# A change to a kernel

A Trainium2 kernel in raw Bass. Each change is traced through the code before it is run; then its result is given, and at the end why.

## The inputs

From the reference program:

~~~python
kernel_name = 'mk_adj_ffn_d1_adj_r2_86e5a4'
~~~

The reference program's inputs, by name, type and shape:

~~~text
x: float32 [512, 128]
adj: int32 [512, 512]
L0_gnn_h_neigh: float32 [512, 128]
L0_gnn_Wq: float32 [128, 128]
L0_gnn_bq: float32 [128]
L0_gnn_Wk: float32 [128, 128]
L0_gnn_bk: float32 [128]
L0_gnn_Wv: float32 [128, 128]
L0_gnn_bv: float32 [128]
L0_gnn_Wo: float32 [128, 128]
L0_gnn_bo: float32 [128]
L0_gnn_E: float32 [2, 128]
L0_ffn_Wr: float32 [128, 8]
L0_ffn_br: float32 [8]
L0_ffn_ln_g: float32 [8, 128]
L0_ffn_ln_b: float32 [8, 128]
L0_ffn_W1: float32 [8, 128, 512]
L0_ffn_b1: float32 [8, 512]
L0_ffn_W2: float32 [8, 512, 128]
L0_ffn_b2: float32 [8, 128]
~~~

## The kernel

This version passes the check below. Parts that the changes do not touch are left out, as marked.

~~~python
from contextlib import ExitStack
import concourse.bass as bass
from concourse import mybir
ALU = mybir.AluOpType
ACT = mybir.ActivationFunctionType
F32 = mybir.dt.float32
F32R = mybir.dt.float32r
BF16 = mybir.dt.bfloat16
I32 = mybir.dt.int32
U32 = mybir.dt.uint32
P = 128
EPS = 1e-5
MASKED = -1e9
LOWEST_MAX = -1e8
TINY = 1e-30
HEAD_ROWS = 32
PARTS = 2
def gnn_ffn_kernel(nc, x, adj, h_neigh, Wq, bq, Wk, bk, Wv, bv, Wo, bo, E, Wr, br, ln_g, ln_b, W1, b1, W2, b2, out):
    T, D = x.shape
    N = h_neigh.shape[0]
    NE, _, F = W1.shape
    NT, NI, FC = T // P, N // P, F // P
    DH = 16
    H = D // DH
    G = 4
    NG = H // G
    HT = 2
    NHALF = NT // HT
    TOK = HT * P
    NU = NHALF * NG
# ... lines 31 to 37 stand in the diff
    LEAD = NS_U + 6
    NP_RING = 2 * G
    NXE_RING = 3
    NH_RING = 8
    HALF_E = NE * FC
    C_E1, C_BK, C_BQ, NEARLY = 0, 1, 2, 3
    C_B1, C_G, C_B = NEARLY, NEARLY + NE * FC, NEARLY + NE * FC + NE
    NROWS = NE * FC + 2 * NE
    with ExitStack() as ctx:
        def sb(name, shape, dt):
            return ctx.enter_context(nc.sbuf_tensor(name, shape, dt))
        def sem(name):
            return ctx.enter_context(nc.semaphore(name))
        bank = [ctx.enter_context(nc.psum_tensor(f"bank{i}", [P, 512], F32)) for i in range(8)]
        S_BANK, X_BANK, O_BANK, MISC = [0, 1], [2, 3, 4], [5, 6], 7
        x_sb = sb("x_sb", [P, NT, D], F32)
# ... lines 54 to 56 left out
        wo_sb = sb("wo_sb", [P, D], F32)
        row_e1 = sb("row_e1", [1, D], F32)
        rows_qk = sb("rows_qk", [2, D], F32)
        rows = sb("rows", [NROWS, D], F32)
# ... lines 61 to 67 left out
        ident = sb("ident", [P, P], F32)
        identb = sb("identb", [P, P], BF16)
        pick_q = sb("pick_q", [P, PARTS, H, MAXROW], F32R)
        pick_k = sb("pick_k", [P, PARTS, H, MAXROW], F32R)
        warm = sb("warm", [P, 512], BF16)
        scrap = sb("scrap", [P, 1], F32)
        half_pow = sb("half_pow", [P, NT], F32)
        euler = sb("euler", [P, HT], F32)
        expert_no = sb("expert_no", [P, NE], F32)
# ... lines 77 to 80 left out
        xn1 = sb("xn1", [P, NT, D], F32)
        xb = sb("xb", [P, NT, D], F32)
        xn1T = sb("xn1T", [P, T], F32)
# ... lines 84 to 90 stand in the diff
        KA = sb("KA", [KROWS, H, N], F32R)
        Va = sb("Va", [P, NI, H, HEAD_ROWS], F32)
        maskb = sb("maskb", [P, NT, N], BF16)
        maskT = sb("maskT", [P, NI, T], BF16)
# ... lines 95 to 102 stand in the diff
        rden = sb("rden", [P, NU, HT * G], F32)
        o_nat = sb("o_nat", [P, NHALF, HT, H, DH], F32)
        o_natT = sb("o_natT", [P, NHALF, TOK], F32)
        x2 = sb("x2", [P, NT, D], F32)
        stats2 = sb("stats2", [P, NT, 6], F32)
        mv2 = sb("mv2", [P, NT, 2], F32)
        vw = sb("vw", [P, NT, 2], F32)
        rvw = sb("rvw", [P, NT, 2], F32)
        sw = sb("sw", [P, NT], F32)
        sdb = sb("sdb", [P, NT], F32)
        xn2 = sb("xn2", [P, NT, D], F32)
        xn2T = sb("xn2T", [P, NHALF, TOK], F32)
        logits = sb("logits", [P, NT, NE], F32)
# ... lines 116 to 122 left out
        wfirst = sb("wfirst", [P, NT, NE], F32)
        wsecond = sb("wsecond", [P, NT, NE], F32)
        wexp = sb("wexp", [P, NT, NE], F32)
# ... lines 126 to 132 stand in the diff
        in_hn, in_wo, in_rows, in_bc, in_adj = (sem(n) for n in ("in_hn", "in_wo", "in_rows", "in_bc", "in_adj"))
        in_x = [sem(f"in_x_{half}") for half in range(NHALF)]
        in_e1, in_bias_rows, in_wk, in_wq, in_wv = (sem(n) for n in ("in_e1", "in_bias_rows", "in_wk", "in_wq", "in_wv"))
        e1_ready, cols_early_ready, early_done = sem("e1_ready"), sem("cols_early_ready"), sem("early_done")
        wq_done, wk_done, wv_done, wqT_ready, wkT_ready, wvT_ready, khi_ready = (
            sem(n) for n in ("wq_done", "wk_done", "wv_done", "wqT_ready", "wkT_ready", "wvT_ready", "khi_ready"))
        va_const_ready, expert_no_ready, warm_ready, half_pow_ready = (
            sem(n) for n in ("va_const_ready", "expert_no_ready", "warm_ready", "half_pow_ready"))
        in_adj2, in_bc2 = sem("in_adj2"), sem("in_bc2")
        in_small, in_w1, in_w2 = sem("in_small"), [sem(f"in_w1_{e}") for e in range(NE)], [sem(f"in_w2_{e}") for e in range(NE)]
        ident_ready, pick_zero, pick_ready, const_ready, pool_step = sem("ident_ready"), sem("pick_zero"), sem("pick_ready"), sem("const_ready"), sem("pool_step")
        dve_step, act_step = sem("dve_step"), sem("act_step")
# ... lines 145 to 158 stand in the diff
        vw_ready, rvw_ready, xn2_ready, xn2T_done, xn2T_ready = (
            sem(n) for n in ("vw_ready", "rvw_ready", "xn2_ready", "xn2T_done", "xn2T_ready"))
        logits_done, gap_ready, egap_ready, wexp_ready, wexpT_done, wexpT_ready, b2_done, acc0_ready, logits_used = (
            sem(n) for n in ("logits_done", "gap_ready", "egap_ready", "wexp_ready", "wexpT_done", "wexpT_ready", "b2_done", "acc0_ready", "logits_used"))
        oT_used = sem("oT_used")
# ... lines 164 to 171 stand in the diff
        def tile_of(r):
            return r // 2 % HT, 2 * (r // (2 * HT)) + r % 2
        @block.sync
        def _(sp):
            sp.dma_start(x_sb[:, 0:HT, :], x[0:TOK, :].rearrange("(t p) d -> p t d", p=P)).then_inc(in_x[0], 16)
            sp.dma_start(w_sb[:, 1, :], Wk).then_inc(in_wk, 16)
            sp.dma_start(rows_qk[0:1, :], bk.rearrange("(a d) -> a d", a=1)).then_inc(in_bias_rows, 16)
            sp.dma_start(rows_qk[1:2, :], bq.rearrange("(a d) -> a d", a=1)).then_inc(in_bias_rows, 16)
            sp.dma_start(adj_sb[:, 0:HT, :], adj[0:TOK, :].rearrange("(t p) n -> p t n", p=P)).then_inc(in_adj, 16)
            sp.dma_start(w_sb[:, 2, :], Wv).then_inc(in_wv, 16)
            sp.dma_start(adj_sb[:, HT:NT, :], adj[TOK:T, :].rearrange("(t p) n -> p t n", p=P)).then_inc(in_adj2, 16)
            sp.dma_start(bv_bc[:], bv.partition_broadcast(P)).then_inc(in_bc, 16)
            sp.dma_start(wo_sb[:], Wo).then_inc(in_wo, 16)
            sp.dma_start(rows[0:NE * FC, :], b1.rearrange("e (c p) -> (e c) p", p=P)).then_inc(in_rows, 16)
            sp.dma_start(rows[NE * FC:NE * FC + NE, :], ln_g).then_inc(in_rows, 16)
# ... lines 187 to 197 stand in the diff
                sp.wait_ge(y_used, NE * (half + 1))
                sp.dma_start(out[half * TOK:(half + 1) * TOK, :].rearrange("(t p) d -> p t d", p=P),
                             acc[:, (NE - 1) % 2, half * HT:(half + 1) * HT, :]).then_inc(stored, 16)
            sp.wait_ge(stored, 16 * NHALF)
        @block.gpsimd
        def _(pool):
            steps = [0]
            def step(ins):
                steps[0] += 1
                ins.then_inc(pool_step, 1)
                pool.wait_ge(pool_step, steps[0])
            pool.dma_start(row_e1[:], E[1:2, :]).then_inc(in_e1, 16)
            step(pool.memset(ident[:], 0.0))
            pool.affine_select(out=ident[:], in_=ident[:], compare_op=ALU.not_equal, fill=1.0, base=0,
                               pattern=[[-1, P]], channel_multiplier=1).then_inc(ident_ready, 1)
            pool.memset(half_pow[:], -0.5)
# ... lines 214 to 217 left out
            def first_rstd(half):
                pool.wait_ge(const_ready, rest[0])
                pool.wait_ge(var1_ready, half + 1)
                pool.tensor_tensor(rstd[:, half * HT:(half + 1) * HT], var_eps[:, half * HT:(half + 1) * HT],
                                   half_pow[:, 0:HT], ALU.pow).then_inc(rstd1_ready, 1)
# ... lines 223 to 235 left out
            pool.memset(Va[:, :, :, DH:DH + 1], 1.0).then_inc(va_const_ready, 1)
# ... lines 237 to 240 left out
            for t in range(HT, NT):
                pool.tensor_scalar(maskb[:, t, :], adj_sb[:, t, :], 0.0, MASKED, ALU.is_equal, ALU.mult).then_inc(maskb2_ready, 1)
            pool.iota(expert_no[:], pattern=[[1, NE]], base=0, channel_multiplier=0,
# ... lines 244 to 249 left out
            for t in range(NT):
                last = pool.tensor_tensor(xb[:, t, :], x_sb[:, t, :], bo_bc[:], ALU.add)
            last.then_inc(xb_ready, 1)
            def w1_rest(e):
                pool.wait_ge(w1hi_ready, e + 1)
                pool.tensor_tensor(w1_part[:, e, 1, :], w1_sb[:, e, :], w1_part[:, e, 0, :].bitcast(F32),
                                   ALU.subtract).then_inc(w1part_ready, 1)
            for e in range(NE // 2):
                w1_rest(e)
# ... lines 259 to 266 stand in the diff
                    for e in range(NE // 2, NE):
# ... lines 268 to 274 stand in the diff
            pe.wait_ge(warm_ready, 1)
            keep_warm(WARM0)
            pe.wait_ge(ident_ready, 1)
            pe.wait_ge(in_hn, 16)
            for i in range(NI):
                last = pe.transpose(bank[2][:, i * P:(i + 1) * P], hn_sb[:, i, :], ident[:])
            last.then_inc(hT_done, 1)
            pe.wait_ge(in_e1, 16)
            pe.transpose(bank[MISC][:, C_E1:C_E1 + 1], row_e1[:], ident[0:1, 0:1]).then_inc(early_done, 1)
            pe.wait_ge(in_wk, 16)
            pe.transpose(bank[1][:, P:2 * P], w_sb[:, 1, :], ident[:]).then_inc(wk_done, 1)
            pe.wait_ge(in_wq, 16)
            pe.transpose(bank[6][:, 0:P], w_sb[:, 0, :], ident[:]).then_inc(wq_done, 1)
            def transpose_xn1(half):
                pe.wait_ge(xn1_ready, half + 1)
                if half == 1:
                    pe.wait_ge(msgT_ready, 1)
# ... lines 292 to 294 left out
            def project_q(half):
                pe.wait_ge(xn1T_ready, half + 1)
                pe.wait_ge(wqT_ready, 1)
                b = bank[(3, 6)[half]][:, half * TOK:(half + 1) * TOK]
                pe.matmul(b, wT[:, 0, :], xn1T[:, half * TOK:(half + 1) * TOK], start=True, stop=True).then_inc(q_done, 1)
            def transpose_wv():
                pe.wait_ge(in_wv, 16)
                pe.wait_ge(wqT_ready, 1)
                pe.transpose(bank[6][:, 0:P], w_sb[:, 2, :], ident[:]).then_inc(wv_done, 1)
            def project_v():
                pe.wait_ge(wvT_ready, 1)
                for i in range(NI):
                    last = pe.matmul(bank[5][:, i * P:(i + 1) * P], msgT[:, i * P:(i + 1) * P], wT[:, 2, :], start=True, stop=True)
                last.then_inc(v_done, 1)
# ... lines 309 to 311 left out
            pe.transpose(bank[MISC][:, C_BK:C_BQ + 1], rows_qk[:], ident[0:2, 0:2]).then_inc(early_done, 1)
            pe.wait_ge(wkT_ready, 1)
            pe.wait_ge(msgT_ready, 1)
            pe.matmul(bank[4][:], wT[:, 1, :], msgT[:], start=True, stop=True).then_inc(k_done, 1)
# ... lines 316 to 323 stand in the diff
                at = slice(0, N) if what == 0 else slice(half * TOK, (half + 1) * TOK)
# ... lines 325 to 341 stand in the diff
                t, j = tile_of(r)
                t += half * HT
                if n == NS_U:
                    pe.wait_ge(const_ready, 4)
                if n == NG * NS_U:
                    pe.wait_ge(const_ready, 5)
# ... lines 348 to 366 stand in the diff
            def transposed_scores(n):
# ... lines 368 to 375 stand in the diff
                    pe.wait_ge(maskT_ready, half + 1)
                if n >= len(X_BANK):
                    pe.wait_ge(exp_done, n - len(X_BANK) + 1)
                b = bank[X_BANK[n % len(X_BANK)]]
                pe.matmul(b[:], identb[:], maskT[:, 2 * ip:2 * ip + 2, half * TOK:(half + 1) * TOK], start=True, stop=False)
                for k in range(2):
                    i = 2 * ip + k
                    last = pe.matmul(b[:, k * TOK:(k + 1) * TOK], KA[:, head, i * P:(i + 1) * P],
                                     QA[:, head, half * TOK:(half + 1) * TOK], start=False, stop=(k == 1))
                last.then_inc(st_done, 1)
            def weighted_values(q):
                u, ip = q // NIP, q % NIP
                half, g = unit[u]
# ... lines 389 to 392 left out
                pe.wait_ge(exp_done, G * (q + 1))
# ... lines 394 to 400 left out
            def transpose_output(u):
                pe.wait_ge(o_ready, u + 1)
                misc_free()
                for t in range(HT):
                    last = pe.transpose(bank[MISC][:, t * P:(t + 1) * P], O_sb[:, u, t * P:(t + 1) * P], ident[:])
                last.then_inc(oT_done, 1)
                misc_uses.append((onat_ready, u + 1))
            def transpose_normalised(half):
                misc_free()
                for t in range(HT):
                    last = pe.transpose(bank[MISC][:, t * P:(t + 1) * P],
                                        o_nat[:, half, t, :, :].rearrange("p h d -> p (h d)"), ident[:])
                last.then_inc(onatT_done, 1)
                misc_uses.append((onatT_ready, half + 1))
            def project(half):
                misc_free()
                for t in range(HT):
                    last = pe.matmul(bank[MISC][:, t * P:(t + 1) * P], o_natT[:, half, t * P:(t + 1) * P], wT[:, 3, :],
                                     start=True, stop=True)
                last.then_inc(proj_done, 1)
                misc_uses.append((x2_ready, half + 1))
            def transpose_xn2(half):
                pe.wait_ge(xn2_ready, half + 1)
                misc_free()
                for t in range(HT):
                    last = pe.transpose(bank[MISC][:, t * P:(t + 1) * P], xn2[:, half * HT + t, :], ident[:])
                last.then_inc(xn2T_done, 1)
                misc_uses.append((xn2T_ready, half + 1))
            def route(half):
                pe.wait_ge(in_small, 32)
                misc_free()
                for t in range(HT):
                    last = pe.matmul(bank[MISC][:, t * NE:(t + 1) * NE], xn2T[:, half, t * P:(t + 1) * P], wr_sb[:],
                                     start=True, stop=True)
                last.then_inc(logits_done, 1)
                misc_uses.append((logits_used, half + 1))
            def transpose_weights(half):
                pe.wait_ge(wexp_ready, half + 1)
                misc_free()
                for t in range(HT):
                    last = pe.transpose(bank[MISC][0:NE, t * P:(t + 1) * P], wexp[:, half * HT + t, :], ident[:])
                last.then_inc(wexpT_done, 1)
                misc_uses.append((wexpT_ready, half + 1))
            def output_bias(half):
                misc_free()
                for t in range(HT):
                    last = pe.matmul(bank[MISC][:, t * P:(t + 1) * P], wexpT[:, half, t * P:(t + 1) * P], b2_sb[:],
                                     start=True, stop=True)
                last.then_inc(b2_done, 1)
                misc_uses.append((acc0_ready, half + 1))
            def hidden(n):
# ... lines 452 to 455 left out
                if n < len(X_BANK):
                    pe.wait_ge(exp_done, NU * NX_U - len(X_BANK) + n + 1)
# ... lines 458 to 464 left out
            def expert_out(n):
                e, c, m = n % HALF_E // FC, n % FC, n // FC
                if n < FC:
                    pe.wait_ge(s_used, NU * NS_U)
# ... lines 469 to 478 left out
            def transpose_masks(half):
                pe.wait_ge(ident_ready, 2)
                if half == 0:
                    pe.wait_ge(maskb_ready, HT)
                else:
                    pe.wait_ge(maskb2_ready, HT)
                misc_free()
                b = bank[MISC][:].bitcast(BF16)
                for i in range(NI):
                    for k in range(HT):
                        last = pe.transpose(b[:, i * TOK + k * P:i * TOK + (k + 1) * P],
                                            maskb[:, half * HT + k, i * P:(i + 1) * P], identb[:])
                last.then_inc(mT_done, 1)
# ... lines 492 to 545 stand in the diff
                if n >= FC:
                    expert_out(n - FC)
                if n in tail:
                    tail[n]()
        @block.scalar
        def _(act):
# ... lines 552 to 554 left out
            act.dma_start(x_sb[:, HT:NT, :], x[TOK:T, :].rearrange("(t p) d -> p t d", p=P)).then_inc(in_x[1], 16)
            act.wait_ge(warm_ready, 1)
            act.activation(scrap[:], warm[:, 0:1], ACT.Exp)
            act.wait_ge(early_done, 1)
            act.activation(cols[:, C_E1:C_E1 + 1], bank[MISC][:, C_E1:C_E1 + 1], ACT.Copy).then_inc(e1_ready, 1)
            act.wait_ge(e1_ready, 1)
# ... lines 561 to 598 stand in the diff
                    act.wait_ge(pv_done, n // G - 1)
                act.activation(PT[:, n % NP_RING, :], bank[X_BANK[n % len(X_BANK)]][:], ACT.Exp).then_inc(exp_done, 1)
            def output(u):
                act.wait_ge(pv_done, NIP * (u + 1))
                act.activation(O_sb[:, u, :], bank[O_BANK[u % 2]][:, 0:TOK], ACT.Copy).then_inc(o_ready, 1)
            def w1_rounded(e):
                act.wait_ge(in_w1[e], 16)
                act.activation(w1_part[:, e, 0, :], w1_sb[:, e, :], ACT.Copy).then_inc(w1hi_ready, 1)
            def from_misc(done, dst, ready, half, rows_=P):
                act.wait_ge(done, half + 1)
                act.activation(dst, bank[MISC][0:rows_, 0:TOK], ACT.Copy).then_inc(ready, 1)
# ... lines 610 to 629 stand in the diff
                act.activation(hid[:, n % NH_RING, :], bank[X_BANK[(NU * NX_U + n) % len(X_BANK)]][:, 0:TOK], ACT.Gelu,
# ... lines 631 to 643 stand in the diff
            steps = [0]
            def step(ins):
                steps[0] += 1
                ins.then_inc(dve_step, 1)
                dve.wait_ge(dve_step, steps[0])
            def first_norm(half):
                ts = range(half * HT, (half + 1) * HT)
                dve.wait_ge(in_x[half], 16)
                for t in ts:
                    last = dve.bn_stats(stats[:, t, :], x_sb[:, t, :])
                step(last)
                for t in ts:
                    last = dve.bn_aggr(mv[:, t, :], stats[:, t, :])
                step(last)
                dve.tensor_scalar(var_eps[:, half * HT:(half + 1) * HT], mv[:, half * HT:(half + 1) * HT, 1], EPS, None,
                                  ALU.add).then_inc(var1_ready, 1)
            def first_norm_b(half):
                dve.wait_ge(rstd1_ready, half + 1)
                for t in range(half * HT, (half + 1) * HT):
                    last = dve.tensor_scalar(xn1[:, t, :], x_sb[:, t, :], mv[:, t, 0:1], rstd[:, t:t + 1], ALU.subtract, ALU.mult)
                last.then_inc(xn1_ready, 1)
# ... lines 665 to 674 stand in the diff
            first_norm(0)
            dve.wait_ge(pick_zero, 2)
            dve.wait_ge(ident_ready, 1)
            head_rows = ident[:].rearrange("p (h d) -> p h d", d=DH).unsqueeze(2).broadcast_to([P, H, 2, DH])
            for part in range(PARTS):
                q_cols = pick_q[:, part, :, :].rearrange("p h (c r d) -> p h c r d", c=2, d=DH)[:, :, part, :, :]
                k_cols = pick_k[:, part, :, :].rearrange("p h (r c d) -> p h r c d", c=2, d=DH)[:, :, :, part, :]
                dve.tensor_copy(q_cols, head_rows).then_inc(pick_ready, 1)
                dve.tensor_copy(k_cols, head_rows).then_inc(pick_ready, 1)
            first_norm_b(0)
# ... lines 685 to 699 stand in the diff
            first_norm_b(1)
            def values():
# ... lines 702 to 704 left out
                for i in range(NI):
                    last = dve.tensor_tensor(Va[:, i, :, 0:DH], bank[5][:, i * P:(i + 1) * P].rearrange("p (h d) -> p h d", d=DH),
                                             bv_bc[:].rearrange("p (h d) -> p h d", d=DH), ALU.add)
                last.then_inc(va_ready, 1)
            def maximum(n):
                u, r = n // NS_U, n % NS_U
# ... lines 711 to 713 left out
                if n == NG * NS_U:
                    dve.wait_ge(maskb2_ready, HT)
                dve.wait_ge(s_done, n + 1)
# ... lines 717 to 729 stand in the diff
                o = bank[MISC][:, 0:TOK].rearrange("p (t j r) -> p t j r", t=HT, j=G)
                d = den[:, u, :].rearrange("p (t j) -> p t j", j=G)
                step(dve.tensor_scalar(d, o[:, :, :, DH], TINY, None, ALU.max))
                step(dve.reciprocal(rden[:, u, :], den[:, u, :]))
                for t in range(HT):
                    r = rden[:, u, t * G:(t + 1) * G].unsqueeze(2).broadcast_to([P, G, DH])
                    last = dve.tensor_tensor(o_nat[:, half, t, G * g:G * g + G, :], o[:, t, :, 0:DH], r, ALU.mult)
                last.then_inc(onat_ready, 1)
            def second_norms(half):
                ts = slice(half * HT, (half + 1) * HT)
                dve.wait_ge(proj_done, half + 1)
                dve.wait_ge(xb_ready, 1)
                dve.tensor_tensor(x2[:, ts, :], bank[MISC][:, 0:TOK].rearrange("p (t d) -> p t d", d=D), xb[:, ts, :],
                                  ALU.add).then_inc(x2_ready, 1)
# ... lines 744 to 746 left out
                step(last)
                for t in range(half * HT, (half + 1) * HT):
                    last = dve.bn_aggr(mv2[:, t, :], stats2[:, t, :])
                step(last)
                dve.tensor_scalar(vw[:, ts, 0], mv2[:, ts, 1], EPS, None, ALU.add)
# ... lines 752 to 762 stand in the diff
                dve.wait_ge(in_bc2, 32)
                dve.wait_ge(logits_done, half + 1)
                for t in tiles:
                    k = t - half * HT
                    last = dve.scalar_tensor_tensor(out=logits[:, t, :], in0=bank[MISC][:, k * NE:(k + 1) * NE],
                                                    scalar=sdb[:, t:t + 1], in1=br_bc[:], op0=ALU.mult, op1=ALU.add)
# ... lines 769 to 772 left out
                step(last)
                dve.tensor_tensor(gap[:, ts], top[:, ts, 1], top[:, ts, 0], ALU.subtract).then_inc(gap_ready, 1)
                for t in tiles:
                    last = dve.max_index(top_at[:, t, :], top[:, t, :], logits[:, t, :])
                step(last)
                dve.tensor_copy(top_no[:, ts, :], top_at[:, ts, 0:2])
            def router_b(half):
                ts, tiles = slice(half * HT, (half + 1) * HT), range(half * HT, (half + 1) * HT)
# ... lines 781 to 789 left out
                dve.tensor_tensor(wexp[:, ts, :], wfirst[:, ts, :], wsecond[:, ts, :], ALU.add).then_inc(wexp_ready, 1)
            def start_sum(half):
                ts = slice(half * HT, (half + 1) * HT)
                dve.wait_ge(b2_done, half + 1)
                dve.tensor_tensor(acc[:, 1, ts, :], bank[MISC][:, 0:TOK].rearrange("p (t d) -> p t d", d=D), x2[:, ts, :],
                                  ALU.add).then_inc(acc0_ready, 1)
                dve.wait_ge(acc0_ready, half + 1)
            def expert_in(m):
                half, e = m // NE, m % NE
                if e == 0:
                    dve.wait_ge(cols_ready, 1)
# ... lines 801 to 804 left out
                step(dve.tensor_scalar(xe[:, z, :], xn2T[:, half, :], cols[:, C_G + e:C_G + e + 1], cols[:, C_B + e:C_B + e + 1],
                                       ALU.mult, ALU.add))
                step(dve.tensor_copy(xe_part[:, z, 0, :], xe[:, z, :]))
                dve.tensor_tensor(xe_part[:, z, 1, :], xe[:, z, :], xe_part[:, z, 0, :].bitcast(F32), ALU.subtract).then_inc(xe_ready, 1)
            def add_expert(m):
                half, e = m // NE, m % NE
# ... lines 811 to 813 left out
                for k in range(HT):
                    t = half * HT + k
                    last = dve.scalar_tensor_tensor(out=acc[:, e % 2, t, :], in0=bank[S_BANK[m % 2]][:, k * P:(k + 1) * P],
                                                    scalar=wexp[:, t, e:e + 1], in1=acc[:, 1 - e % 2, t, :],
                                                    op0=ALU.mult, op1=ALU.add)
                last.then_inc(y_used, 1)
# ... lines 820 to 829 stand in the diff
                    normalise(0)
            normalise(1)
# ... lines 832 to 841 left out
            for m in range(NHALF * NE):
                if m + NXE_RING < NHALF * NE:
# ... lines 844 to 848 left out
                    second_norms_b(1)
                if m == 3:
# ... lines 851 to 857 stand in the diff
        'L0_ffn_b1', 'L0_ffn_W2', 'L0_ffn_b2']
_OUTS = [((512, 128), 'float32')]
def kernel(**inputs):
# ... lines 861 to 866 left out
    for name in _INS:
        a = _np.ascontiguousarray(inputs[name])
        arrays[f"in_{name}_dram"] = a
        args.append(nc.dram_tensor(f"in_{name}_dram", a.shape, _mybir.dt.from_np(a.dtype), kind="ExternalInput").ap())
    for i, (shape, dtype) in enumerate(_OUTS):
        dt = _mybir.dt.from_np(_np.dtype(dtype))
        args.append(nc.dram_tensor(f"out_{i}_dram", shape, dt, kind="ExternalOutput").ap())
# ... lines 874 to 877 left out
~~~

## The check

Each version is built for the chip and then run in the instruction-level simulator with its race detector on. The run must end, and the outputs must be finite and agree with the reference within bounds. A version can fail by a data race, a semaphore race, a deadlock, NaN or inf, wrong values, a read of memory that it has not written, or a refusal by the build. The simulator fills memory that was never written with NaN and refuses most reads of bytes that still belong to an earlier tile.

## Change 1, to the kernel above

~~~diff
--- before.py
+++ after.py
@@ -31,7 +31,7 @@
     KROWS = 96
     MAXROW = 4 * DH
     WARM0, WARM1, WARM2, WARM3, WARM4, WARM5 = 7, 3, 1, 5, 3, 3
-    assert D == P and N == 512 and T == 512 and H == 8
+    assert NE == 2 * NU and D == P and N == 512 and T == 512 and H == 8
     NS_U = HT * G
     NIP = NI // 2
     NX_U = NIP * G
@@ -84,7 +84,6 @@
         wT = sb("wT", [P, 4, D], F32)
         cols = sb("cols", [P, NEARLY + NROWS], F32)
         msgT = sb("msgT", [P, N], F32)
-        q_full = sb("q_full", [P, TOK], F32)
         q_part = sb("q_part", [P, PARTS, T], F32R)
         k_part = sb("k_part", [P, PARTS, N], F32R)
         QA = sb("QA", [KROWS, H, T], F32R)
@@ -95,8 +94,8 @@
         junk = sb("junk", [P, 2, N], BF16)
         mx = sb("mx", [P, NU, NS_U], F32)
         nmax = sb("nmax", [P, NU, NS_U], F32)
-        nmax_part = sb("nmax_part", [P, NU, HT, PARTS, G], F32R)
-        nmaxT = sb("nmaxT", [PARTS * G, NU, TOK], F32)
+        nmax_part = sb("nmax_part", [P, NU + 1, HT, PARTS * G], F32R)
+        nmaxT = sb("nmaxT", [PARTS * G, NU + 1, TOK], F32)
         PT = sb("PT", [P, NP_RING, 512], F32)
         O_sb = sb("O_sb", [P, NU, TOK], F32)
         den = sb("den", [P, NU, HT * G], F32)
@@ -126,7 +125,6 @@
         wexpT = sb("wexpT", [NE, NHALF, TOK], F32)
         w1_part = sb("w1_part", [P, NE, PARTS, F], F32R)
         xe = sb("xe", [P, NXE_RING, TOK], F32)
-        k_full = xe[:, 0:N // TOK, :].rearrange("p a n -> p (a n)")
         xe_part = sb("xe_part", [P, NXE_RING, PARTS, TOK], F32R)
         hid = PT[:, :, 0:TOK]
         acc = sb("acc", [P, 2, NT, D], F32)
@@ -145,14 +143,15 @@
         var1_ready, rstd1_ready, xn1_ready, xn1T_ready = sem("var1_ready"), sem("rstd1_ready"), sem("xn1_ready"), sem("xn1T_ready")
         xT_done, w_done, hT_done, rows_done, wo_done, q_done, k_done, v_done, mT_done = (
             sem(n) for n in ("xT_done", "w_done", "hT_done", "rows_done", "wo_done", "q_done", "k_done", "v_done", "mT_done"))
-        wT_ready, cols_ready, msgT_ready, kfull_ready, qpart_ready, kpart_ready = (
-            sem(n) for n in ("wT_ready", "cols_ready", "msgT_ready", "kfull_ready", "qpart_ready", "kpart_ready"))
+        wT_ready, cols_ready, msgT_ready, qpart_ready, kpart_ready = (
+            sem(n) for n in ("wT_ready", "cols_ready", "msgT_ready", "qpart_ready", "kpart_ready"))
         va_ready, maskb_ready, maskT_ready, woT_ready, xb_ready = (
             sem(n) for n in ("va_ready", "maskb_ready", "maskT_ready", "woT_ready", "xb_ready"))
         maskb2_ready = sem("maskb2_ready")
         picked, heads_ready = sem("picked"), sem("heads_ready")
         s_done, s_used = sem("s_done"), sem("s_used")
         nmax_ready, nmaxT_done, nmaxT_ready, nmax_in = sem("nmax_ready"), sem("nmaxT_done"), sem("nmaxT_ready"), sem("nmax_in")
+        nmax_in_first = sem("nmax_in_first")
         st_done, exp_done, pv_done, o_ready = sem("st_done"), sem("exp_done"), sem("pv_done"), sem("o_ready")
         oT_done, onat_ready, onatT_done, onatT_ready, proj_done, x2_ready = (
             sem(n) for n in ("oT_done", "onat_ready", "onatT_done", "onatT_ready", "proj_done", "x2_ready"))
@@ -164,8 +163,9 @@
         w1hi_ready, w1part_ready, xe_ready, f1_done, hid_ready, f2_done, y_used, stored = (
             sem(n) for n in ("w1hi_ready", "w1part_ready", "xe_ready", "f1_done", "hid_ready", "f2_done", "y_used", "stored"))
         block = ctx.enter_context(nc.Block())
+        maxima_of = [(0, 0, G // 2), (0, G // 2, G)] + [(u, 0, G) for u in range(1, NU)]
         unit = [(half, g) for half in range(NHALF) for g in range(NG)]
-        picks = [(what, pair) for pair in range(H // 2) for what in (1, 0)]
+        picks = [(what, pair) for pair in range(H // 2) for what in (0, 1)]
         picks += [(2, pair) for pair in range(H // 2)]
         PICK_BANK = [(4, 6, 3)[n % 3] for n in range(H)] + [6] * (H // 2)
         pick_at = {0: H, 2: H + 1, 5: H + 2, 7: H + 3}
@@ -187,11 +187,12 @@
             sp.dma_start(rows[NE * FC + NE:NROWS, :], ln_b).then_inc(in_rows, 16)
             for e in range(NE):
                 sp.dma_start(w1_sb[:, e, :], W1[e]).then_inc(in_w1[e], 16)
-            for u, (half, g) in enumerate(unit):
-                sp.wait_ge(nmaxT_ready, u + 1)
-                sp.dma_start(QA[MAXROW:MAXROW + PARTS, G * g:G * g + G, half * TOK:(half + 1) * TOK].bitcast(F32),
-                             nmaxT[:, u, :]).then_inc(nmax_in, 16)
-                if u < NE // 2:
+            for m, (u, a, b) in enumerate(maxima_of):
+                half, g = unit[u]
+                sp.wait_ge(nmaxT_ready, m + 1)
+                sp.dma_start(QA[MAXROW:MAXROW + PARTS, G * g + a:G * g + b, half * TOK:(half + 1) * TOK].bitcast(F32),
+                             nmaxT[0:PARTS * (b - a), m, :]).then_inc(nmax_in if m else nmax_in_first, 16)
+                if b == G:
                     for e in (2 * u, 2 * u + 1):
                         sp.dma_start(w2_sb[:, e, :, :], W2[e].rearrange("(c p) d -> p c d", p=P)).then_inc(in_w2[e], 16)
             for half in range(NHALF):
@@ -259,8 +260,8 @@
             for half in range(NHALF):
                 ts = slice(half * HT, (half + 1) * HT)
                 pool.wait_ge(vw_ready, half + 1)
-                pool.tensor_tensor(rvw[:, ts, :].rearrange("p t k -> p (t k)"), vw[:, ts, :].rearrange("p t k -> p (t k)"),
-                                   half_pow[:], ALU.pow).then_inc(rvw_ready, 1)
+                for k in (1, 0):
+                    pool.tensor_tensor(rvw[:, ts, k], vw[:, ts, k], half_pow[:, 0:HT], ALU.pow).then_inc(rvw_ready, 1)
                 pool.wait_ge(gap_ready, half + 1)
                 pool.tensor_tensor(egap[:, ts], euler[:], gap[:, ts], ALU.pow).then_inc(egap_ready, 1)
                 if half == 0:
@@ -268,7 +269,7 @@
                         w1_rest(e)
         @block.tensor
         def _(pe):
-            misc_uses = [(cols_early_ready, 1)]
+            misc_uses = [(cols_early_ready, 2)]
             def keep_warm(times):
                 for _ in range(times):
                     pe.matmul(bank[2][:], warm[:, 0:P], warm[:], start=True, stop=True)
@@ -316,8 +317,6 @@
             project_q(0)
             transpose_wv()
             keep_warm(WARM1)
-            project_v()
-            keep_warm(WARM2)
             def pick(n):
                 what, pair = picks[n]
                 half = max(what - 1, 0)
@@ -325,17 +324,21 @@
                 src, pick_w = (k_part, pick_k) if what == 0 else (q_part, pick_q)
                 if what == 0:
                     pe.wait_ge(kpart_ready, 1)
-                else:
+                if what or n == PICK_BANK.index(3):
                     pe.wait_ge(qpart_ready, half + 1)
                 pe.wait_ge(pick_ready, 2 * PARTS)
+                if n == PICK_BANK.index(6):
+                    pe.wait_ge(wvT_ready, 1)
                 former = [m for m in range(n) if PICK_BANK[m] == PICK_BANK[n]]
                 if former:
-                    pe.wait_ge(heads_ready, 2 * (former[-1] + 1))
+                    pe.wait_ge(heads_ready, evacuated(former[-1], 1))
                 b = bank[PICK_BANK[n]]
                 for part in range(PARTS):
                     last = pe.matmul(b[:, at], pick_w[:, part, 2 * pair:2 * pair + 2, :].rearrange("p a r -> p (a r)"),
                                      src[:, part, at], start=(part == 0), stop=(part == PARTS - 1))
                 last.then_inc(picked, 1)
+            def evacuated(n, a):
+                return 2 * (n - n % 2) + 2 * a + n % 2 + 1 if n < H else 2 * n + a + 1
             def score(n):
                 u, r = n // NS_U, n % NS_U
                 half, g = unit[u]
@@ -348,19 +351,20 @@
                 if t % HT == 0:
                     pair = (G * g + j) // 2
                     last_pick = max(picks.index((1 + half, pair)), picks.index((0, pair)))
-                    pe.wait_ge(heads_ready, 2 * last_pick + 1 + j % 2)
+                    pe.wait_ge(heads_ready, evacuated(last_pick, j % 2))
                 if n >= 2:
                     pe.wait_ge(s_used, n - 1)
                 pe.matmul(bank[S_BANK[n % 2]][:], QA[:, G * g + j, t * P:(t + 1) * P], KA[:, G * g + j, :],
                           start=True, stop=True).then_inc(s_done, 1)
-            def transpose_maxima(u):
-                pe.wait_ge(nmax_ready, u + 1)
-                misc_free()
-                for t in range(HT):
-                    last = pe.transpose(bank[MISC][0:PARTS * G, t * P:(t + 1) * P],
-                                        nmax_part[:, u, t, :, :].bitcast(F32).rearrange("p a b -> p (a b)"), ident[:])
+            def transpose_maxima(m):
+                rows_m = PARTS * (maxima_of[m][2] - maxima_of[m][1])
+                pe.wait_ge(nmax_ready, m + 1)
+                misc_free()
+                for t in range(HT):
+                    last = pe.transpose(bank[MISC][0:rows_m, t * P:(t + 1) * P],
+                                        nmax_part[:, m, t, 0:rows_m].bitcast(F32), ident[:])
                 last.then_inc(nmaxT_done, 1)
-                misc_uses.append((nmaxT_ready, u + 1))
+                misc_uses.append((nmaxT_ready, m + 1))
             def misc_free():
                 if misc_uses:
                     pe.wait_ge(*misc_uses[-1])
@@ -368,8 +372,12 @@
                 u, r = n // NX_U, n % NX_U
                 half, g = unit[u]
                 ip, head = r // G, G * g + r % G
-                if r == 0:
+                if n == 0:
+                    pe.wait_ge(nmax_in_first, 16)
+                elif r == 0:
                     pe.wait_ge(nmax_in, 16 * (u + 1))
+                if n == G // 2:
+                    pe.wait_ge(nmax_in, 16)
                 if n == 0:
                     pe.wait_ge(heads_ready, 2 * H)
                 if n % (NG * NX_U) == 0:
@@ -492,54 +500,53 @@
                 misc_uses.append((maskT_ready, half + 1))
             pick(0)
             pick(1)
+            project_v()
             keep_warm(WARM3)
             pe.wait_ge(const_ready, 2)
             for n in range(NS_U):
                 score(n)
                 if n < H - 2:
                     pick(n + 2)
-                if n == 3:
+                if n == 4:
                     transpose_xn1(1)
-                if n == NS_U - 1:
-                    transpose_masks(0)
+                if n == 6:
+                    transpose_maxima(0)
+            transpose_masks(0)
             for n in range(NS_U, NS_U + 2):
                 score(n)
             pe.wait_ge(heads_ready, 2 * H)
             project_q(1)
             keep_warm(WARM4)
-            transpose_maxima(0)
-            pe.wait_ge(in_rows, 16 * 3)
-            pe.wait_ge(in_wo, 16)
-            keep_warm(2)
-            misc_free()
-            pe.transpose(bank[MISC][:, 0:NROWS], rows[:], ident[0:NROWS, 0:NROWS])
-            pe.transpose(bank[MISC][:, P:2 * P], wo_sb[:], ident[:]).then_inc(rows_done, 1)
-            misc_uses.append((woT_ready, 1))
+            transpose_maxima(1)
             score(NS_U + 2)
-            keep_warm(WARM5)
-            score(NS_U + 3)
-            keep_warm(WARM5)
-            scored = NS_U + 4
-            late = {5: lambda: transpose_masks(1), 13: lambda: transpose_output(0), 21: lambda: transpose_output(1),
-                    23: lambda: transpose_normalised(0), 25: lambda: project(0), 27: lambda: transpose_output(2),
-                    29: lambda: transpose_xn2(0), 31: lambda: route(0)}
+            scored = NS_U + 3
+            def transpose_rows():
+                pe.wait_ge(in_rows, 16 * 3)
+                pe.wait_ge(in_wo, 16)
+                misc_free()
+                pe.transpose(bank[MISC][:, 0:NROWS], rows[:], ident[0:NROWS, 0:NROWS])
+                pe.transpose(bank[MISC][:, P:2 * P], wo_sb[:], ident[:]).then_inc(rows_done, 1)
+                misc_uses.append((woT_ready, 1))
+            late = {7: transpose_rows, 5: lambda: transpose_masks(1), 13: lambda: transpose_output(0), 20: lambda: transpose_output(1),
+                    22: lambda: transpose_normalised(0), 24: lambda: project(0), 26: lambda: transpose_output(2),
+                    28: lambda: transpose_xn2(0), 30: lambda: route(0)}
             for n in range(NU * NX_U):
                 transposed_scores(n)
                 if n in pick_at:
                     pick(pick_at[n])
-                while scored < min(n + 1 + LEAD, 2 * n + 2 + NS_U + 4, NU * NS_U):
+                while scored < min(n + 1 + LEAD, 2 * n + 2 + NS_U + 3, NU * NS_U):
                     score(scored)
                     scored += 1
                 if n % NX_U == 3 and n // NX_U + 1 < NU:
-                    transpose_maxima(n // NX_U + 1)
+                    transpose_maxima(n // NX_U + 2)
                 if n % G == 1 and n >= G + 1:
                     weighted_values(n // G - 1)
                 if n in late:
                     late[n]()
             tail = {1: lambda: weighted_values(NU * NIP - 1), 3: lambda: transpose_output(3),
-                    6: lambda: transpose_weights(0), 8: lambda: output_bias(0),
-                    10: lambda: transpose_normalised(1), 12: lambda: project(1), 17: lambda: transpose_xn2(1),
-                    19: lambda: route(1), 25: lambda: transpose_weights(1), 27: lambda: output_bias(1)}
+                    8: lambda: transpose_weights(0), 10: lambda: output_bias(0),
+                    12: lambda: transpose_normalised(1), 14: lambda: project(1), 20: lambda: transpose_xn2(1),
+                    22: lambda: route(1), 27: lambda: transpose_weights(1), 29: lambda: output_bias(1)}
             for n in range(NHALF * HALF_E + FC):
                 if n < NHALF * HALF_E:
                     hidden(n)
@@ -561,38 +568,38 @@
             act.wait_ge(hT_done, 1)
             act.activation(msgT[:], bank[2][:], ACT.Identity, bias=cols[:, C_E1:C_E1 + 1]).then_inc(msgT_ready, 1)
             act.wait_ge(early_done, 2)
-            act.activation(cols[:, C_BK:C_BQ + 1], bank[MISC][:, C_BK:C_BQ + 1], ACT.Copy).then_inc(cols_early_ready, 1)
-            act.wait_ge(cols_early_ready, 1)
+            act.activation(cols[:, C_BK:C_BK + 1], bank[MISC][:, C_BK:C_BK + 1], ACT.Copy).then_inc(cols_early_ready, 1)
+            act.activation(cols[:, C_BQ:C_BQ + 1], bank[MISC][:, C_BQ:C_BQ + 1], ACT.Copy, scale=float(DH) ** -0.5).then_inc(cols_early_ready, 1)
+            act.wait_ge(cols_early_ready, 2)
             act.wait_ge(k_done, 1)
             act.activation(k_part[:, 0, :], bank[4][:], ACT.Identity, bias=cols[:, C_BK:C_BK + 1]).then_inc(khi_ready, 1)
-            act.activation(k_full[:], bank[4][:], ACT.Identity, bias=cols[:, C_BK:C_BK + 1]).then_inc(kfull_ready, 1)
             act.wait_ge(wv_done, 1)
             act.activation(wT[:, 2, :], bank[6][:, 0:P], ACT.Copy).then_inc(wvT_ready, 1)
-            def heads(n):
+            def head(n, a):
                 what, pair = picks[n]
                 at = slice(0, N) if what == 0 else slice((what - 1) * TOK, what * TOK)
                 act.wait_ge(picked, n + 1)
-                for a in range(2):
-                    act.activation((QA if what else KA)[0:MAXROW, 2 * pair + a, at],
-                                   bank[PICK_BANK[n]][64 * a:64 * (a + 1), at], ACT.Copy).then_inc(heads_ready, 1)
+                act.activation((QA if what else KA)[0:MAXROW, 2 * pair + a, at],
+                               bank[PICK_BANK[n]][64 * a:64 * (a + 1), at], ACT.Copy).then_inc(heads_ready, 1)
             def masks(half):
                 act.wait_ge(mT_done, half + 1)
                 act.activation(maskT[:, :, half * TOK:(half + 1) * TOK], bank[MISC][:].bitcast(BF16).rearrange("p (i t) -> p i t", i=NI),
                                ACT.Copy).then_inc(maskT_ready, 1)
-            def maxima(u):
-                act.wait_ge(nmaxT_done, u + 1)
-                act.activation(nmaxT[:, u, :], bank[MISC][0:PARTS * G, 0:TOK], ACT.Copy).then_inc(nmaxT_ready, 1)
-            for n in range(H):
-                heads(n)
-                if n == 5:
+            def maxima(m):
+                rows_m = PARTS * (maxima_of[m][2] - maxima_of[m][1])
+                act.wait_ge(nmaxT_done, m + 1)
+                act.activation(nmaxT[0:rows_m, m, :], bank[MISC][0:rows_m, 0:TOK], ACT.Copy).then_inc(nmaxT_ready, 1)
+            for pair in range(H // 2):
+                for a in range(2):
+                    head(2 * pair, a)
+                    head(2 * pair + 1, a)
+                if pair == 3:
+                    maxima(0)
+                if pair == 2:
                     act.wait_ge(xT_done, 2)
                     act.activation(xn1T[:, TOK:T], bank[2][:, 0:TOK], ACT.Copy).then_inc(xn1T_ready, 1)
             masks(0)
-            maxima(0)
-            act.wait_ge(rows_done, 1)
-            act.activation(cols[:, NEARLY:NEARLY + NROWS], bank[MISC][:, 0:NROWS], ACT.Copy).then_inc(cols_ready, 1)
-            act.activation(wT[:, 3, :], bank[MISC][:, P:2 * P], ACT.Copy).then_inc(woT_ready, 1)
-            act.wait_ge(cols_ready, 1)
+            maxima(1)
             def exponential(n):
                 act.wait_ge(st_done, n + 1)
                 if n >= NP_RING:
@@ -610,20 +617,27 @@
             for n in range(NU * NX_U):
                 exponential(n)
                 if n in pick_at:
-                    heads(pick_at[n])
+                    head(pick_at[n], 0)
+                    head(pick_at[n], 1)
                 if n == 5:
                     masks(1)
+                if n == 7:
+                    act.wait_ge(rows_done, 1)
+                    act.activation(cols[:, NEARLY:NEARLY + NROWS], bank[MISC][:, 0:NROWS], ACT.Copy).then_inc(cols_ready, 1)
+                    act.activation(wT[:, 3, :], bank[MISC][:, P:2 * P], ACT.Copy).then_inc(woT_ready, 1)
                 if n % NX_U == 3 and n // NX_U + 1 < NU:
-                    maxima(n // NX_U + 1)
+                    maxima(n // NX_U + 2)
                 if n % NX_U == 1 and n > NX_U:
                     output(n // NX_U - 1)
                 if n % 2 == 0 and 2 <= n < 2 + 2 * NE:
                     w1_rounded(n // 2 - 1)
-                if n == 23:
+                if n == 22:
                     from_misc(onatT_done, o_natT[:, 0, :], onatT_ready, 0)
-                if n == 29:
+                if n == 28:
                     from_misc(xn2T_done, xn2T[:, 0, :], xn2T_ready, 0)
             for n in range(NHALF * HALF_E):
+                if n == 0:
+                    act.wait_ge(cols_ready, 1)
                 act.wait_ge(f1_done, n + 1)
                 if n >= NH_RING:
                     act.wait_ge(f2_done, n - NH_RING + 1)
@@ -631,13 +645,13 @@
                                bias=cols[:, C_B1 + n % HALF_E:C_B1 + n % HALF_E + 1]).then_inc(hid_ready, 1)
                 if n == 1:
                     output(NU - 1)
-                if n == 6:
+                if n == 8:
                     from_misc(wexpT_done, wexpT[:, 0, :], wexpT_ready, 0, NE)
-                if n == 10:
+                if n == 12:
                     from_misc(onatT_done, o_natT[:, 1, :], onatT_ready, 1)
-                if n == 17:
+                if n == 20:
                     from_misc(xn2T_done, xn2T[:, 1, :], xn2T_ready, 1)
-                if n == 25:
+                if n == 27:
                     from_misc(wexpT_done, wexpT[:, 1, :], wexpT_ready, 1, NE)
         @block.vector
         def _(dve):
@@ -665,10 +679,11 @@
             def queries(half):
                 at = slice(half * TOK, (half + 1) * TOK)
                 dve.wait_ge(q_done, half + 1)
-                step(dve.tensor_scalar(q_full[:], bank[(3, 6)[half]][:, at], cols[:, C_BQ:C_BQ + 1], float(DH) ** -0.5,
-                                       ALU.add, ALU.mult))
-                step(dve.tensor_copy(q_part[:, 0, at], q_full[:]))
-                dve.tensor_tensor(q_part[:, 1, at], q_full[:], q_part[:, 0, at].bitcast(F32), ALU.subtract).then_inc(qpart_ready, 1)
+                step(dve.tensor_scalar(q_part[:, 0, at], bank[(3, 6)[half]][:, at], cols[:, C_BQ:C_BQ + 1], None, ALU.add))
+            def query_rests(half):
+                at = slice(half * TOK, (half + 1) * TOK)
+                dve.scalar_tensor_tensor(out=q_part[:, 1, at], in0=bank[(3, 6)[half]][:, at], scalar=cols[:, C_BQ:C_BQ + 1],
+                                         in1=q_part[:, 0, at].bitcast(F32), op0=ALU.add, op1=ALU.subtract).then_inc(qpart_ready, 1)
             dve.memset(warm[:], 0.0).then_inc(warm_ready, 1)
             dve.memset(pick_q[:].bitcast(F32), 0.0).then_inc(pick_zero, 1)
             dve.memset(pick_k[:].bitcast(F32), 0.0).then_inc(pick_zero, 1)
@@ -685,15 +700,16 @@
             dve.wait_ge(wk_done, 1)
             dve.tensor_copy(wT[:, 1, :], bank[1][:, P:2 * P]).then_inc(wkT_ready, 1)
             dve.wait_ge(wq_done, 1)
-            dve.tensor_copy(wT[:, 0, :], bank[6][:, 0:P]).then_inc(wqT_ready, 1)
+            dve.tensor_scalar(wT[:, 0, :], bank[6][:, 0:P], float(DH) ** -0.5, None, ALU.mult).then_inc(wqT_ready, 1)
             dve.wait_ge(xT_done, 1)
             dve.tensor_copy(xn1T[:, 0:TOK], bank[0][:, 0:TOK]).then_inc(xn1T_ready, 1)
             first_norm(1)
-            dve.wait_ge(cols_early_ready, 1)
+            dve.wait_ge(cols_early_ready, 2)
             queries(0)
             dve.wait_ge(khi_ready, 1)
-            dve.wait_ge(kfull_ready, 1)
-            dve.tensor_tensor(k_part[:, 1, :], k_full[:], k_part[:, 0, :].bitcast(F32), ALU.subtract).then_inc(kpart_ready, 1)
+            dve.scalar_tensor_tensor(out=k_part[:, 1, :], in0=bank[4][:], scalar=cols[:, C_BK:C_BK + 1],
+                                     in1=k_part[:, 0, :].bitcast(F32), op0=ALU.add, op1=ALU.subtract).then_inc(kpart_ready, 1)
+            query_rests(0)
             dve.wait_ge(in_adj, 16)
             for t in range(HT):
                 dve.tensor_scalar(maskb[:, t, :], adj_sb[:, t, :], 0.0, MASKED, ALU.is_equal, ALU.mult).then_inc(maskb_ready, 1)
@@ -717,13 +733,14 @@
                 dve.tensor_tensor_reduce(out=junk[:, n % 2, :], in0=bank[S_BANK[n % 2]][:],
                                          in1=maskb[:, unit[u][0] * HT + t, :], scale=1.0, scalar=-3e38,
                                          op0=ALU.add, op1=ALU.max, accum_out=mx[:, u, t * G + j:t * G + j + 1]).then_inc(s_used, 1)
-            def negative_maxima(u):
-                dve.wait_ge(s_used, NS_U * (u + 1))
-                nm = nmax[:, u, :].rearrange("p (t j) -> p t j", j=G)
-                step(dve.tensor_scalar(nmax[:, u, :], mx[:, u, :], LOWEST_MAX, -1.0, ALU.max, ALU.mult))
-                step(dve.tensor_copy(nmax_part[:, u, :, 0, :], nm))
-                dve.tensor_tensor(nmax_part[:, u, :, 1, :], nm, nmax_part[:, u, :, 0, :].bitcast(F32),
-                                  ALU.subtract).then_inc(nmax_ready, 1)
+            def negative_maxima(m):
+                u, a, b = maxima_of[m]
+                dve.wait_ge(s_used, NS_U * u + HT * b)
+                nm = nmax[:, u, :].rearrange("p (t j) -> p t j", j=G)[:, :, a:b]
+                parts = [nmax_part[:, m, :, part * (b - a):(part + 1) * (b - a)] for part in range(PARTS)]
+                step(dve.tensor_scalar(nm, mx[:, u, :].rearrange("p (t j) -> p t j", j=G)[:, :, a:b], LOWEST_MAX, -1.0, ALU.max, ALU.mult))
+                step(dve.tensor_copy(parts[0], nm))
+                dve.tensor_tensor(parts[1], nm, parts[0].bitcast(F32), ALU.subtract).then_inc(nmax_ready, 1)
             def normalise(u):
                 half, g = unit[u]
                 dve.wait_ge(oT_done, u + 1)
@@ -752,11 +769,12 @@
                 dve.tensor_scalar(vw[:, ts, 1], mv2[:, ts, 1], 1.0 + EPS, EPS * EPS, ALU.mult, ALU.add).then_inc(vw_ready, 1)
             def second_norms_b(half):
                 ts = slice(half * HT, (half + 1) * HT)
-                dve.wait_ge(rvw_ready, half + 1)
+                dve.wait_ge(rvw_ready, 2 * half + 1)
                 for t in range(half * HT, (half + 1) * HT):
                     last = dve.tensor_scalar(xn2[:, t, :], x2[:, t, :], mv2[:, t, 0:1], rvw[:, t, 1:2], ALU.subtract, ALU.mult)
                 last.then_inc(xn2_ready, 1)
                 step(dve.tensor_tensor(sw[:, ts], vw[:, ts, 1], rvw[:, ts, 1], ALU.mult))
+                dve.wait_ge(rvw_ready, 2 * half + 2)
                 step(dve.tensor_tensor(sdb[:, ts], sw[:, ts], rvw[:, ts, 0], ALU.mult))
             def router(half):
                 ts, tiles = slice(half * HT, (half + 1) * HT), range(half * HT, (half + 1) * HT)
@@ -820,10 +838,13 @@
                 dve.wait_ge(y_used, m + 1)
             for n in range(NU * NS_U):
                 maximum(n)
+                if n == NS_U // 2 - 1:
+                    negative_maxima(0)
                 if n % NS_U == NS_U - 1:
-                    negative_maxima(n // NS_U)
+                    negative_maxima(n // NS_U + 1)
                 if n == NS_U + 1:
                     queries(1)
+                    query_rests(1)
                 if n == NS_U + 3:
                     values()
                 if n == LEAD + 13:
@@ -851,7 +872,7 @@
                     router(1)
                 if m == 4:
                     router_b(1)
-                if m == 5:
+                if m == 6:
                     start_sum(1)
 _INS = ['x', 'adj', 'L0_gnn_h_neigh', 'L0_gnn_Wq', 'L0_gnn_bq', 'L0_gnn_Wk', 'L0_gnn_bk', 'L0_gnn_Wv', 'L0_gnn_bv',
         'L0_gnn_Wo', 'L0_gnn_bo', 'L0_gnn_E', 'L0_ffn_Wr', 'L0_ffn_br', 'L0_ffn_ln_g', 'L0_ffn_ln_b', 'L0_ffn_W1',
~~~

### Trace

1. Hunks in order.
 - The assert adds `NE == 2 * NU`.
 - `q_full`, `k_full` and `kfull_ready` are dropped.
 - `nmax_part` and `nmaxT` grow to NU+1 slots. `nmax_in_first` and `maxima_of` are new.
 - `picks` runs (0, 1) instead of (1, 0).
 - SP sends five maxima DMAs.
 - Pool splits `rvw` in two.
 - PE has new pick waits and `evacuated`, with moved `project_v`, maxima, mask and row transposes and new `late`/`tail` numbers.
 - ACT scales `C_BQ`, splits `heads` into `head(n, a)`, and moves its MISC reads.
 - DVE scales wT[0], adds `query_rests`, computes k's rest from bank 4, generalises `negative_maxima`, waits twice on `rvw_ready`, and moves `start_sum(1)` to m=6.

2. Sizes: D=128, H=8, G=4, NG=2, NU=4, so NE=8. NS_U=8, NX_U=8, LEAD=14. `nmax_part` grows by 64 bytes and `nmaxT` by 1024; `q_full` frees 1024. The net growth is 64 bytes per partition. One semaphore leaves and one enters.

3. Query arithmetic. wT[0] is multiplied by 0.25, and `C_BQ` is copied with scale 0.25, so bank + bias equals the old (q + b)·0.25, and the power of two is exact. ACT increments `cols_early_ready` twice, and DVE, ACT and `misc_uses` ask for 2. `queries` steps on `q_part[:, 0]` before `query_rests` reads it. `scalar_tensor_tensor` takes one PSUM tensor and one SBUF tensor, which the Trainium skill's PSUM page allows (at most one tensor input from PSUM). K is the same: DVE waits `khi_ready`, which also takes ACT off bank 4.

4. Does a pick overwrite a bank still being read? Pick 0 uses bank 4 after `kpart_ready`. Pick 1 uses bank 6: it is `PICK_BANK.index(6)`, waits `wvT_ready` for ACT's read, and waits `qpart_ready`. Pick 2 is a K pick in bank 3, where DVE still re-reads q in `query_rests(0)`. The changed condition `what or n == PICK_BANK.index(3)` makes it wait `qpart_ready >= 1`. Picks 8 to 11 wait `qpart_ready >= 2`, incremented after the second read of bank 6. All banks are covered.

5. `evacuated`. ACT's order is (0,0), (1,0), (0,1), (1,1), then (2,0)... The count is 4·(n//2) + 2a + n%2 + 1, which is the formula: (0,1) gives 3, (2,1) gives 7, (7,1) gives 16. For n=8 it gives 17 and 18, matching the two calls in the loop. Score 0 waits for evacuated(1,0)=2; score 4 waits for (3,0)=6. Pick 5 in bank 3 waits for 7, which needs head(3,0), hence pick 3, issued earlier. Pick 7 waits for 11; ACT reaches 12 before it blocks on `xT_done >= 2`. PE issues that transpose at n=4. Nothing circular.

6. Early maxima. Scores 0 to 3 are (t,j) = (0,0), (0,1), (1,0), (1,1), so `s_used >= 4` covers j in 0:2. For m=1 the wait is 8, for m=4 it is 32. The parts lie at 0:2 and 2:4 in part-major order, `rows_m`=4, and the DMA target QA[64:66, 0:2, 0:256] receives 2·2·256 elements in that order. Could the DMA change rows that scores still read? Scores 4 to 7 read heads 2 and 3, and scores 0 to 3 finished before `nmax_ready`. Disjoint bytes.

7. Maxima semaphores. The DMA page's warning concerns two DMAs in flight sharing one semaphore. m=0 and m=1 can overlap, but m=0 has `nmax_in_first`. PE waits `nmax_in >= 16` at n=2, while m=2's DMA descends from `transpose_maxima(2)`, issued at n=3. The 32 wait at n=8 precedes `transpose_maxima(3)` at n=11, and the 48 wait at n=16 precedes n=19. The 64 wait at n=24 matches m=1..4. Heads 0 and 1 are used at n=0 and 1, heads 2 and 3 from n=2. The 16 cannot be met by a mixture.

8. Prologue on MISC. PE order: maxima 0, masks 0, maxima 1. ACT order: maxima(0) after pair 3, masks(0), maxima(1). Each PE use waits for the prior reader through `misc_free`. `project_q(1)` waits `heads_ready >= 16` and `xn1T_ready >= 2`. DVE asks for it after maximum 9, and score 9 is already issued. No cycle.

9. Main loop. At n=3 scores below 18 are issued, so maximum 15 and `nmax_ready` 3 are reachable. At n=11 scores below 26 cover maximum 23. By n=17 all 32 are issued, so n=19 is met. Score 16 is issued at n=2 after pick 8 at n=0. MISC sequence on both sides: 3 maxima, 5 masks, 7 rows, 11 maxima, 13 output, 19, 20, 22, 24, 26, 28, 30. ACT output(1) at n=17 requires pv 4, issued by PE at 17, so PE 20 is met. Output(2) at 25 serves PE 26. `woT_ready` is waited by `misc_free` at n=11, before project(0) at 24. ACT waits `cols_ready` before its first Gelu.

10. Pool powers. k=1 goes first; DVE waits 2·half+1 before `rvw[:, t, 1:2]` and 2·half+2 before `rvw[:, ts, 0]`. For half 1 these are 3 and 4. The operands are [P,2] on SBUF.

11. Expert tail. FC is F // P = 512 // 128 = 4. With FC=4, at PE n=10 hidden(10) is expert 2, within the ring of 3. PE n=12 issues expert_out(8), needing an earlier add, after the bias at 10. PE 20 and 22 reach hidden expert 5 and expert_out m=4, needing about `y_used` 3; router(1) sits at m=3. PE 29 needs expert 7 and earlier adds, while `start_sum(1)` waits at m=6, before half 1's first add at m=8. ACT's 8, 12, 20, 27 pair with PE's 8, 12, 20, 27, each after its own Gelu. The lines placing `add_expert` and `start_sum(0)` are left out; with the printed m=3, 4 and 6 no cycle shows.

12. Removed waits. `kfull_ready` guarded only `k_full`, now gone. `keep_warm` writes bank 2, which PE last released through `msgT_ready` and later `xn1T_ready`. Clean.

13. Weighing. The riskiest new access is pick 2 into bank 3 while DVE re-reads q there; `if what or n == PICK_BANK.index(3)` closes it. The split maxima DMA closes through `nmax_in_first`. The residual doubt is the unprinted tail schedule. The forecast is a pass.

Verdict before the run: it passes the check (chance of passing: 86 in 100).

### Result

The version passed the check.

## Why change 1 passed

A near version failed with a semaphore race:

~~~text
SemaphoreRace: SP (I-75) increments semaphore 183:nmax_in from 16 to 32 and is not ordered after PE (I-318)'s wait for it >= 16, which can be met by SP (I-73) (incremented it to 16) and also by this update: on hardware the wait may pass after either.
~~~

From that version to this one:

~~~diff
--- before.py
+++ after.py
@@ -152,4 +152,5 @@
         s_done, s_used = sem("s_done"), sem("s_used")
         nmax_ready, nmaxT_done, nmaxT_ready, nmax_in = sem("nmax_ready"), sem("nmaxT_done"), sem("nmaxT_ready"), sem("nmax_in")
+        nmax_in_first = sem("nmax_in_first")
         st_done, exp_done, pv_done, o_ready = sem("st_done"), sem("exp_done"), sem("pv_done"), sem("o_ready")
         oT_done, onat_ready, onatT_done, onatT_ready, proj_done, x2_ready = (
@@ -191,5 +192,5 @@
                 sp.wait_ge(nmaxT_ready, m + 1)
                 sp.dma_start(QA[MAXROW:MAXROW + PARTS, G * g + a:G * g + b, half * TOK:(half + 1) * TOK].bitcast(F32),
-                             nmaxT[0:PARTS * (b - a), m, :]).then_inc(nmax_in, 16)
+                             nmaxT[0:PARTS * (b - a), m, :]).then_inc(nmax_in if m else nmax_in_first, 16)
                 if b == G:
                     for e in (2 * u, 2 * u + 1):
@@ -372,8 +373,10 @@
                 half, g = unit[u]
                 ip, head = r // G, G * g + r % G
-                if r == 0:
-                    pe.wait_ge(nmax_in, 16 * (u + 1 + (u > 0)))
+                if n == 0:
+                    pe.wait_ge(nmax_in_first, 16)
+                elif r == 0:
+                    pe.wait_ge(nmax_in, 16 * (u + 1))
                 if n == G // 2:
-                    pe.wait_ge(nmax_in, 16 * 2)
+                    pe.wait_ge(nmax_in, 16)
                 if n == 0:
                     pe.wait_ge(heads_ready, 2 * H)
~~~

Both the near version and the passing one send the unit-0 maxima rows with two SP DMAs, m=0 and m=1. SP waits only `nmaxT_ready` between them, so nothing makes m=0's data land before m=1 is issued.

In the near version both incremented `nmax_in`. PE's wait for >= 16 (the one at `n == 0`, the only place where its formulas give 16) could be met by I-73, and I-75's rise to 32 was ordered neither after that wait nor after I-73's increment. The message names the wait and both increments.

The Trainium skill's DMA page gives the hardware reason. A DMA's 16 counts its engines, and two DMAs in flight on one semaphore can mix their counts, so PE could read rows of `QA` before the DMA has written them. No chip run of this kernel is shown.

The passing line is `then_inc(nmax_in if m else nmax_in_first, 16)`, with `pe.wait_ge(nmax_in_first, 16)` at n=0 and `pe.wait_ge(nmax_in, 16)` at n=2.

`nmax_in` then counts m=1 to m=4 only. PE passes 16 at n=2 and issues `transpose_maxima(2)` at n=3. It passes 32 at n=8 before maxima 3 at n=11, and 48 at n=16 before maxima 4 at n=19. Each next DMA therefore descends from PE work placed after the former wait.

The trace in hindsight. The forecast was right. Step 7 decided it: separate semaphores for m=0 and m=1, and waits of 16, 32, 48 and 64 that each precede the next increment's source. Its numbers recount correctly.

Step 12 is right that `kfull_ready` guarded only `k_full`. Before the change pick 0 was a Q pick that waited `qpart_ready`, and `project_v`'s wait for `wvT_ready`, placed before it, held it off `bank[4]` until ACT's two reads. Now pick 0 is a K pick and waits `kpart_ready`, which DVE increments after `khi_ready` and its own read of that bank.

Step 11 rested on left-out lines for `add_expert` and `start_sum(0)`. The pass settles in the simulator that the tail has no deadlock. No second fault was named.

To carry over. When one DMA is split into two that may be in flight together and a consumer waits for the first alone, check that they do not share a semaphore. Then check, for each later threshold, that the next increment descends from work after the wait, or from the increments that the wait counts.
